# A change to a kernel

A Trainium2 kernel in raw Bass. Each change is traced through the code before it is run; then its result is given, and at the end why.

## The inputs

From the reference program:

~~~python
kernel_name = 'mk_dlrm_tower_d1_rec_r8_303dd6'
~~~

The reference program's inputs, by name, type and shape:

~~~text
dense_ctx: float32 [1024, 16]
ids: int32 [1024, 32]
tbl_0: float32 [12500, 64]
tbl_1: float32 [125000, 64]
tbl_2: float32 [1000, 64]
tbl_3: float32 [12500, 64]
tbl_4: float32 [12500, 64]
tbl_5: float32 [125000, 64]
tbl_6: float32 [12500, 64]
tbl_7: float32 [125000, 64]
tbl_8: float32 [1000, 64]
tbl_9: float32 [1000, 64]
tbl_10: float32 [1000, 64]
tbl_11: float32 [1000, 64]
tbl_12: float32 [1250, 64]
tbl_13: float32 [1000, 64]
tbl_14: float32 [1250, 64]
tbl_15: float32 [12500, 64]
tbl_16: float32 [1250, 64]
tbl_17: float32 [1000, 64]
tbl_18: float32 [12500, 64]
tbl_19: float32 [1250, 64]
tbl_20: float32 [12500, 64]
tbl_21: float32 [12500, 64]
tbl_22: float32 [1250, 64]
tbl_23: float32 [1000, 64]
tbl_24: float32 [1250, 64]
tbl_25: float32 [1250, 64]
tbl_26: float32 [1000, 64]
tbl_27: float32 [1000, 64]
tbl_28: float32 [1000, 64]
tbl_29: float32 [1000, 64]
tbl_30: float32 [1000, 64]
tbl_31: float32 [1000, 64]
W_top1: float32 [512, 512]
b_top1: float32 [512]
W_top2: float32 [512, 256]
b_top2: float32 [256]
W_top3: float32 [256, 1]
L0_rec_kernel: float32 [64, 496, 64]
~~~

## The kernel

This version passes the check below.

~~~python
from contextlib import ExitStack
import numpy as np
import concourse.bass as bass
from concourse import mybir
F32 = mybir.dt.float32
I32 = mybir.dt.int32
ALU = mybir.AluOpType
ACT = mybir.ActivationFunctionType
AX_X = mybir.AxisListType.X
P = 128
FIELDS = 32
EMBED = 64
BATCH = 1024
DENSE = 16
HID1, HID2 = 512, 256
TILES = BATCH // P
PAIRS = FIELDS * (FIELDS - 1) // 2
HALVES = 2
SLOTS = 8
BANK = SLOTS * EMBED
GROUPS = 4
GROUP = FIELDS // GROUPS
GROUP_PAIRS = GROUP // 2
def full(m, c):
    return [(m, SLOTS * c, SLOTS, 0)]
def ragged(a):
    m, i = GROUP_PAIRS * a, SLOTS * a
    return [(m + 1, i, 3, 0), (m + 2, i, 5, 3)], [(m, i, 1, 0), (m + 3, i, 7, 1)]
def plan_blocks():
    order = ["SS", "STSTSS", "TSTSTSTSTS", "TSTTSTTSTTSTTS"]
    blocks = []
    for a in range(GROUPS):
        x, y = ragged(a)
        fulls = [full(GROUP_PAIRS * a + d, c) for d in range(GROUP_PAIRS) for c in range(a)]
        turned = [fulls.pop(0) for _ in range(order[a].count("T"))]
        straight = [x, *fulls, y]
        blocks += [(turned.pop(0), True) if kind == "T" else (straight.pop(0), False) for kind in order[a]]
    return blocks
PLAN = plan_blocks()
BLOCKS = [b for b, _ in PLAN]
TURNED = [t for _, t in PLAN]
NB = len(BLOCKS)
NT = sum(TURNED)
NS = NB - NT
T_INDEX = [sum(TURNED[:n]) for n in range(NB)]
S_INDEX = [n - T_INDEX[n] for n in range(NB)]
TURNED_AT = [n for n in range(NB) if TURNED[n]]
GROUP_OF = [max(m for m, _, _, _ in b) // GROUP_PAIRS for b in BLOCKS]
FIRST = [GROUP_OF.index(g) for g in range(GROUPS)]
LOW = SLOTS // 2
ON_DVE = 4
USLOTS = 3
SRING = 5
TRING = 10
EMBS = 3
def places(n):
    out = []
    for half in range(HALVES):
        for m, i0, w, at in BLOCKS[n]:
            out += [(half * SLOTS + at + d, i0 + d, 2 * m + half) for d in range(w) if i0 + d < 2 * m + half]
    return out
def act_slots(n):
    return [s for s, _, _ in places(n) if s < HALVES * SLOTS - ON_DVE]
ACT_COLUMN = [sum(len(act_slots(k)) for k in range(n) if not TURNED[k]) for n in range(NB)]
ON_ACT = sum(len(act_slots(n)) for n in range(NB) if not TURNED[n])
STRAIGHT = ON_ACT + NS * ON_DVE
S_CHUNKS = (STRAIGHT + DENSE) // P
T_CHUNKS = NT * HALVES * SLOTS // P
CHUNKS = S_CHUNKS + T_CHUNKS
QUAD = 32
SUMS = P // 2
assert (STRAIGHT + DENSE) % P == 0 and (NT * HALVES * SLOTS) % P == 0 and CHUNKS == 4
assert FIRST == sorted(FIRST)
def sum_place(g):
    return g // SUMS, QUAD * (g % (P // QUAD)), g % SUMS // (P // QUAD)
def pair_row(i, j):
    return i * (2 * FIELDS - i - 1) // 2 + j - i - 1
def w1_rows():
    straight = [n for n in range(NB) if not TURNED[n]]
    rows = [pair_row(i, j) for n in straight for s, i, j in places(n) if s in act_slots(n)]
    rows += [pair_row(i, j) for n in straight for s, i, j in places(n) if s not in act_slots(n)]
    rows += range(PAIRS, PAIRS + DENSE)
    rows += [None] * (T_CHUNKS * P)
    for n in range(NB):
        if TURNED[n]:
            (m, i0, _, _), = BLOCKS[n]
            for half in range(HALVES):
                for d in range(SLOTS):
                    chunk, quad, place = sum_place((T_INDEX[n] * HALVES + half) * LOW + d // 2)
                    rows[(S_CHUNKS + chunk) * P + quad + 2 * place + d % 2] = pair_row(i0 + d, 2 * m + half)
    return rows
K_PER_LOAD = 2
CHUNK = NT // T_CHUNKS
HALF = CHUNK // 2
LATE_SUMS_AT = (0, 2)
MLP_AT = {5: "spread", 8: "hidden1", 11: "hidden2", 13: "logit"}
SUMS_AT = (20, 22)
TURN_AT = {24: 0, 26: 1, 28: 2, 30: 3}
def bank_steps():
    steps = []
    for t in range(TILES):
        for n in range(NB):
            if t == 0 and n in FIRST:
                steps.append((f"turn{FIRST.index(n)}", 0))
            if t > 0 and n == LATE_SUMS_AT[1]:
                steps.append(("sums1", t - 1))
            if t > 0 and n in MLP_AT:
                steps.append((MLP_AT[n], t - 1))
            if n == SUMS_AT[1]:
                steps.append(("sums0", t))
            if t + 1 < TILES and n in TURN_AT:
                steps.append((f"turn{TURN_AT[n]}", t + 1))
    return steps + [(step, TILES - 1) for step in ("sums1", *MLP_AT.values())]
BANK_STEP = {step: at for at, step in enumerate(bank_steps())}
READY = {step: at for at, step in enumerate((s for s in bank_steps() if "sums" not in s[0]), 1)}
def build(nc, ids, tables, k_pairs, dense, w1, b1, w2, b2, w3, ident, pick, out):
    with ExitStack() as ctx:
        def sb(name, shape, dt=F32):
            return ctx.enter_context(nc.sbuf_tensor(name, shape, dt))
        def sem(name):
            return ctx.enter_context(nc.semaphore(name))
        k_sb = sb("k_sb", [P, NB * BANK])
        emb = [sb(f"emb{u}", [P, FIELDS * EMBED]) for u in range(EMBS)]
        emb_t = [sb(f"emb_t{u}", [P, FIELDS // 2, P]) for u in range(2)]
        prod_s = [sb(f"prod_s{s}", [P, HALVES * BANK]) for s in range(SRING)]
        prod_t = [sb(f"prod_t{s}", [P, HALVES * BANK]) for s in range(TRING)]
        h0 = [sb(f"h0_{t}", [P, STRAIGHT + DENSE]) for t in range(TILES)]
        h0_t = sb("h0_t", [P, 4, P])
        h1_t = sb("h1_t", [P, 4, P])
        h2_t = sb("h2_t", [P, 2, P])
        y_row = sb("y_row", [1, BATCH])
        w1_sb = sb("w1_sb", [P, 4, HID1])
        w2_sb = sb("w2_sb", [P, 4, HID2])
        w3_sb = sb("w3_sb", [P, 2])
        b1_sb = sb("b1_sb", [P, 4])
        b2_sb = sb("b2_sb", [P, 2])
        id_sb = sb("id_sb", [P, P])
        pick_sb = sb("pick_sb", [P, 62])
        ids_sb = sb("ids_sb", [P, TILES, FIELDS], I32)
        u_ps = [ctx.enter_context(nc.psum_tensor(f"u_ps{s}", [P, HALVES * BANK], F32)) for s in range(USLOTS)]
        side_ps = ctx.enter_context(nc.psum_tensor("side_ps", [P, 4, P], F32))
        acc_ps = ctx.enter_context(nc.psum_tensor("acc_ps", [P, 2, 2 * P], F32))
        ids_loaded = sem("ids_loaded")
        id_loaded = sem("id_loaded")
        weights_loaded = sem("weights_loaded")
        dense_loaded = sem("dense_loaded")
        gathered = [[sem(f"gathered{b}_{g}") for g in range(GROUPS)] for b in range(EMBS)]
        k_loaded = [sem(f"k_loaded{c}") for c in range(NB // K_PER_LOAD)]
        u_ready = sem("u_ready")
        multiplied = sem("multiplied")
        summed_v = sem("summed_v")
        summed_a = sem("summed_a")
        acc_copied = sem("acc_copied")
        picked = sem("picked")
        side_ready = sem("side_ready")
        side_copied = sem("side_copied")
        stored = sem("stored")
        block = ctx.enter_context(nc.Block())
        @block.gpsimd
        def _(pool):
            pool.wait_ge(ids_loaded, 16)
            for t in range(TILES):
                if t >= EMBS:
                    pool.wait_ge(multiplied, (t - EMBS + 1) * NB)
                for f in range(FIELDS):
                    nc.gpsimd.indirect_dma_start(
                        emb[t % EMBS][:, f * EMBED:(f + 1) * EMBED], None, tables[f],
                        bass.IndirectOffsetOnAxis(ap=ids_sb[:, t, f:f + 1], axis=0),
                    ).then_inc(gathered[t % EMBS][f // GROUP], 16)
        @block.sync
        def _(sp):
            sp.dma_start(ids_sb[:], ids.rearrange("(t p) f -> p t f", p=P)).then_inc(ids_loaded, 16)
            sp.dma_start(id_sb[:], ident).then_inc(id_loaded, 16)
            for c in range(NB // K_PER_LOAD):
                cols = slice(c * K_PER_LOAD * BANK, (c + 1) * K_PER_LOAD * BANK)
                sp.dma_start(k_sb[:, cols], k_pairs[:, cols]).then_inc(k_loaded[c], 16)
                if c == 3:
                    sp.dma_start(pick_sb[:], pick).then_inc(id_loaded, 16)
            for t in range(TILES):
                sp.dma_start(h0[t][:, STRAIGHT:], dense[bass.ts(t, P), :]).then_inc(dense_loaded, 16)
            sp.dma_start(w1_sb[:], w1.rearrange("(c p) n -> p c n", p=P)).then_inc(weights_loaded, 16)
            sp.dma_start(w2_sb[:], w2.rearrange("(c p) n -> p c n", p=P)).then_inc(weights_loaded, 16)
            sp.dma_start(w3_sb[:], w3).then_inc(weights_loaded, 16)
            sp.dma_start(b1_sb[:], b1).then_inc(weights_loaded, 16)
            sp.dma_start(b2_sb[:], b2).then_inc(weights_loaded, 16)
            for t in range(TILES):
                sp.wait_ge(side_copied, BANK_STEP["logit", t] + 1)
                sp.dma_start(out[:, bass.ts(t, P)], y_row[:, bass.ts(t, P)]).then_inc(stored, 16)
            sp.wait_ge(stored, 16 * TILES)
        @block.scalar
        def _(act):
            def copy_turned(t, g):
                act.wait_ge(side_ready, READY[f"turn{g}", t])
                if t >= 2:
                    act.wait_ge(multiplied, (t - 1) * NB)
                nc.scalar.activation(emb_t[t % 2][:, g * GROUP_PAIRS:(g + 1) * GROUP_PAIRS], side_ps[:], ACT.Copy,
                                     ).then_inc(side_copied, 1)
            def sum_block(t, n):
                act.wait_ge(multiplied, t * NB + n + 1)
                product = prod_s[(t * NS + S_INDEX[n]) % SRING]
                for at, s in enumerate(act_slots(n)):
                    slot = product[:, s * EMBED:(s + 1) * EMBED]
                    column = ACT_COLUMN[n] + at
                    last = nc.scalar.activation(slot, slot, ACT.Copy, accum_out=acc_ps[:, t % 2, column:column + 1])
                last.then_inc(summed_a, 1)
            def copy_acc(t):
                act.wait_ge(summed_a, (t + 1) * NS)
                nc.scalar.activation(h0[t][:, :ON_ACT], acc_ps[:, t % 2, :ON_ACT], ACT.Copy).then_inc(acc_copied, 1)
            def copy_sums(t, chunk):
                act.wait_ge(picked, t * NT + (chunk + 1) * CHUNK)
                nc.scalar.activation(h0_t[:, S_CHUNKS + chunk], side_ps[:, 0], ACT.Copy).then_inc(side_copied, 1)
            def mlp_step(t, step):
                act.wait_ge(side_ready, READY[step, t])
                if step == "spread":
                    last = nc.scalar.activation(h0_t[:, :S_CHUNKS], side_ps[:, :S_CHUNKS], ACT.Copy)
                elif step == "hidden1":
                    for m in range(4):
                        last = nc.scalar.activation(h1_t[:, m], side_ps[:, m], ACT.Relu, bias=b1_sb[:, m:m + 1])
                elif step == "hidden2":
                    for m in range(2):
                        last = nc.scalar.activation(h2_t[:, m], side_ps[:, m], ACT.Relu, bias=b2_sb[:, m:m + 1])
                else:
                    last = nc.scalar.activation(y_row[:, bass.ts(t, P)], side_ps[0:1, 0], ACT.Copy)
                last.then_inc(side_copied, 1)
            for t in range(TILES):
                if t == 1:
                    act.wait_ge(weights_loaded, 80)
                for n in range(NB):
                    if t == 0 and n in FIRST:
                        copy_turned(0, FIRST.index(n))
                    if t > 0 and n == 1:
                        copy_acc(t - 1)
                    if t > 0 and n == LATE_SUMS_AT[1]:
                        copy_sums(t - 1, 1)
                    if t > 0 and n in MLP_AT:
                        mlp_step(t - 1, MLP_AT[n])
                    if n == SUMS_AT[1]:
                        copy_sums(t, 0)
                    if t + 1 < TILES and n in TURN_AT:
                        copy_turned(t + 1, TURN_AT[n])
                    if not TURNED[n]:
                        sum_block(t, n)
            copy_acc(TILES - 1)
            copy_sums(TILES - 1, 1)
            for step in MLP_AT.values():
                mlp_step(TILES - 1, step)
        @block.vector
        def _(dve):
            def multiply(t, n):
                dve.wait_ge(u_ready, t * NB + n + 1)
                u = u_ps[(t * NB + n) % USLOTS][:].rearrange("p (h x) -> p h x", h=HALVES)
                if TURNED[n]:
                    at = t * NT + T_INDEX[n]
                    if at >= TRING:
                        dve.wait_ge(picked, at - TRING + 1)
                    (_, i0, _, _), = BLOCKS[n]
                    low = emb_t[t % 2][:, i0 // 2:i0 // 2 + LOW, :].rearrange("p k b -> p (k b)")
                    last = nc.vector.tensor_tensor(
                        prod_t[at % TRING][:].rearrange("p (h x) -> p h x", h=HALVES), u,
                        low.unsqueeze(1).to_broadcast([P, HALVES, BANK]), ALU.mult)
                else:
                    at = t * NS + S_INDEX[n]
                    if at >= SRING:
                        dve.wait_ge(summed_a, at - SRING + 1)
                        dve.wait_ge(summed_v, at - SRING + 1)
                    product = prod_s[at % SRING][:].rearrange("p (h x) -> p h x", h=HALVES)
                    for _, i0, w, s in BLOCKS[n]:
                        cols = slice(s * EMBED, (s + w) * EMBED)
                        low = emb[t % EMBS][:, i0 * EMBED:(i0 + w) * EMBED]
                        last = nc.vector.tensor_tensor(
                            product[:, :, cols], u[:, :, cols],
                            low.unsqueeze(1).to_broadcast([P, HALVES, w * EMBED]), ALU.mult)
                last.then_inc(multiplied, 1)
            def sum_block(t, n):
                dve.wait_ge(multiplied, t * NB + n + 1)
                product = prod_s[(t * NS + S_INDEX[n]) % SRING]
                cols = slice((HALVES * SLOTS - ON_DVE) * EMBED, HALVES * SLOTS * EMBED)
                column = ON_ACT + S_INDEX[n] * ON_DVE
                nc.vector.tensor_reduce(h0[t][:, column:column + ON_DVE],
                                        product[:, cols].rearrange("p (n e) -> p n e", e=EMBED), AX_X, ALU.add,
                                        ).then_inc(summed_v, 1)
            for t in range(TILES):
                for n in range(NB):
                    multiply(t, n)
                    if n > 0 and not TURNED[n - 1]:
                        sum_block(t, n - 1)
                if not TURNED[NB - 1]:
                    sum_block(t, NB - 1)
        @block.tensor
        def _(pe):
            def side_free(step, t):
                if BANK_STEP[step, t] > 0:
                    pe.wait_ge(side_copied, BANK_STEP[step, t])
            def turn_group(t, g):
                pe.wait_ge(gathered[t % EMBS][g], 16 * GROUP * (t // EMBS + 1))
                side_free(f"turn{g}", t)
                for d in range(GROUP_PAIRS):
                    m = GROUP_PAIRS * g + d
                    last = nc.tensor.transpose(side_ps[:, d], emb[t % EMBS][:, 2 * m * EMBED:(2 * m + 2) * EMBED],
                                               id_sb[:])
                last.then_inc(side_ready, 1)
            def block_u(t, n):
                at = t * NB + n
                pe.wait_ge(side_copied, BANK_STEP[f"turn{GROUP_OF[n]}", t] + 1)
                if at >= USLOTS:
                    pe.wait_ge(multiplied, at - USLOTS + 1)
                if t == 0:
                    pe.wait_ge(k_loaded[n // K_PER_LOAD], 16)
                u = u_ps[at % USLOTS]
                for m, _, w, s in BLOCKS[n]:
                    if TURNED[n]:
                        for d in range(LOW):
                            for half in range(HALVES):
                                rows = slice(half * EMBED, (half + 1) * EMBED)
                                last = nc.tensor.matmul(
                                    u[:, half * BANK + d * P:half * BANK + (d + 1) * P],
                                    k_sb[rows, n * BANK + d * P:n * BANK + (d + 1) * P],
                                    emb_t[t % 2][rows, m], start=True, stop=True)
                        continue
                    for half in range(HALVES):
                        rows = slice(half * EMBED, (half + 1) * EMBED)
                        last = nc.tensor.matmul(
                            u[:, half * BANK + s * EMBED:half * BANK + (s + w) * EMBED],
                            emb_t[t % 2][rows, m],
                            k_sb[rows, n * BANK + s * EMBED:n * BANK + (s + w) * EMBED], start=True, stop=True)
                last.then_inc(u_ready, 1)
            def pick_sums(t, chunk, half):
                if half == 0:
                    side_free(f"sums{chunk}", t)
                for b in range(half * HALF, (half + 1) * HALF):
                    at = t * NT + chunk * CHUNK + b
                    pe.wait_ge(multiplied, t * NB + TURNED_AT[chunk * CHUNK + b] + 1)
                    for d in range(HALVES * LOW):
                        _, quad, place = sum_place(b * HALVES * LOW + d)
                        last = nc.tensor.matmul(side_ps[quad:quad + QUAD, 0],
                                                pick_sb[:, 30 - 2 * place:62 - 2 * place],
                                                prod_t[at % TRING][:, d * P:(d + 1) * P],
                                                start=(place == 0), stop=(place == QUAD // 2 - 1))
                    last.then_inc(picked, 1)
            def mlp_step(t, step):
                side_free(step, t)
                if step == "spread":
                    pe.wait_ge(summed_v, (t + 1) * NS)
                    pe.wait_ge(acc_copied, t + 1)
                    for c in range(S_CHUNKS):
                        last = nc.tensor.transpose(side_ps[:, c], h0[t][:, c * P:(c + 1) * P], id_sb[:])
                elif step == "hidden1":
                    for m in range(4):
                        for c in range(4):
                            last = nc.tensor.matmul(side_ps[:, m], w1_sb[:, c, m * P:(m + 1) * P], h0_t[:, c],
                                                    start=(c == 0), stop=(c == 3))
                elif step == "hidden2":
                    for m in range(2):
                        for c in range(4):
                            last = nc.tensor.matmul(side_ps[:, m], w2_sb[:, c, m * P:(m + 1) * P], h1_t[:, c],
                                                    start=(c == 0), stop=(c == 3))
                else:
                    for c in range(2):
                        last = nc.tensor.matmul(side_ps[0:1, 0], w3_sb[:, c:c + 1], h2_t[:, c],
                                                start=(c == 0), stop=(c == 1))
                last.then_inc(side_ready, 1)
            pe.wait_ge(id_loaded, 32)
            for t in range(TILES):
                if t == 1:
                    pe.wait_ge(weights_loaded, 80)
                    pe.wait_ge(dense_loaded, 16 * TILES)
                for n in range(NB):
                    if t == 0 and n in FIRST:
                        turn_group(0, FIRST.index(n))
                    block_u(t, n)
                    if t > 0 and n in LATE_SUMS_AT:
                        pick_sums(t - 1, 1, LATE_SUMS_AT.index(n))
                    if t > 0 and n in MLP_AT:
                        mlp_step(t - 1, MLP_AT[n])
                    if n in SUMS_AT:
                        pick_sums(t, 0, SUMS_AT.index(n))
                    if t + 1 < TILES and n in TURN_AT:
                        turn_group(t + 1, TURN_AT[n])
            for half in range(2):
                pick_sums(TILES - 1, 1, half)
            for step in MLP_AT.values():
                mlp_step(TILES - 1, step)
def by_partition(v):
    return np.ascontiguousarray(np.asarray(v).reshape(-1, P).T)
def k_by_block(k):
    order = np.full((HALVES, NB, SLOTS), PAIRS)
    for n in range(NB):
        for s, i, j in places(n):
            order[s // SLOTS, n, s % SLOTS] = pair_row(i, j)
    padded = np.concatenate([k, np.zeros((EMBED, 1, EMBED), k.dtype)], axis=1)
    return np.concatenate([padded[:, order[half].reshape(-1)].reshape(EMBED, -1) for half in range(HALVES)])
def kernel(**inputs):
    import concourse.bacc as bacc
    from concourse.bass_utils import run_bass_kernel_spmd
    pick = np.zeros((P, 62), np.float32)
    pick[:EMBED, 30] = 1
    pick[EMBED:, 31] = 1
    arrays = {
        "ids": np.asarray(inputs["ids"]),
        "k_pairs": np.ascontiguousarray(k_by_block(np.asarray(inputs["L0_rec_kernel"]))),
        "dense": np.asarray(inputs["dense_ctx"]),
        "w1": np.asarray(inputs["W_top1"])[w1_rows()],
        "b1": by_partition(inputs["b_top1"]),
        "w2": np.asarray(inputs["W_top2"]),
        "b2": by_partition(inputs["b_top2"]),
        "w3": by_partition(inputs["W_top3"]),
        "ident": np.eye(P, dtype=np.float32),
        "pick": pick,
    }
    for f in range(FIELDS):
        arrays[f"tbl_{f}"] = np.asarray(inputs[f"tbl_{f}"])
    nc = bacc.Bacc("TRN2", target_bir_lowering=False, num_devices=1)
    ap = {n: nc.dram_tensor(n, a.shape, mybir.dt.from_np(a.dtype), kind="ExternalInput").ap()
          for n, a in arrays.items()}
    out = nc.dram_tensor("out", (1, BATCH), F32, kind="ExternalOutput").ap()
    build(nc, ap["ids"], [ap[f"tbl_{f}"] for f in range(FIELDS)], ap["k_pairs"], ap["dense"],
          ap["w1"], ap["b1"], ap["w2"], ap["b2"], ap["w3"], ap["ident"], ap["pick"], out)
    r = run_bass_kernel_spmd(nc, [arrays], core_ids=[0])
    return r.results[0]["out"].reshape(BATCH, 1)
~~~

## The check

Each version is built for the chip and then run in the instruction-level simulator with its race detector on. The run must end, and the outputs must be finite and agree with the reference within bounds. A version can fail by a data race, a semaphore race, a deadlock, NaN or inf, wrong values, a read of memory that it has not written, or a refusal by the build. The simulator fills memory that was never written with NaN and refuses most reads of bytes that still belong to an earlier tile.

## Change 1, to the kernel above

~~~diff
--- before.py
+++ after.py
@@ -27,14 +27,13 @@
     m, i = GROUP_PAIRS * a, SLOTS * a
     return [(m + 1, i, 3, 0), (m + 2, i, 5, 3)], [(m, i, 1, 0), (m + 3, i, 7, 1)]
 def plan_blocks():
-    order = ["SS", "STSTSS", "TSTSTSTSTS", "TSTTSTTSTTSTTS"]
+    order = ["SS", "TSSTSS", "TSTTSTSTSS", "TSTTSTSTTSTTTS"]
     blocks = []
     for a in range(GROUPS):
         x, y = ragged(a)
         fulls = [full(GROUP_PAIRS * a + d, c) for d in range(GROUP_PAIRS) for c in range(a)]
-        turned = [fulls.pop(0) for _ in range(order[a].count("T"))]
-        straight = [x, *fulls, y]
-        blocks += [(turned.pop(0), True) if kind == "T" else (straight.pop(0), False) for kind in order[a]]
+        blocks += zip([*fulls[:2 * a], x, *fulls[2 * a:], y], [kind == "T" for kind in order[a]], strict=True)
+    assert all(len(b) == 1 and b[0][2] == SLOTS for b, turned in blocks if turned)
     return blocks
 PLAN = plan_blocks()
 BLOCKS = [b for b, _ in PLAN]
@@ -45,13 +44,15 @@
 T_INDEX = [sum(TURNED[:n]) for n in range(NB)]
 S_INDEX = [n - T_INDEX[n] for n in range(NB)]
 TURNED_AT = [n for n in range(NB) if TURNED[n]]
-GROUP_OF = [max(m for m, _, _, _ in b) // GROUP_PAIRS for b in BLOCKS]
-FIRST = [GROUP_OF.index(g) for g in range(GROUPS)]
+FIRST_PARTS = [(0, 4), (4, 6), (6, 8), (8, 10), (10, 12), (12, 14), (14, 16)]
+PARTS = [(0, 8), (8, 16)]
+PART_OF = [next(p for p, (_, stop) in enumerate(FIRST_PARTS) if max(m for m, _, _, _ in b) < stop) for b in BLOCKS]
+FIRST = [PART_OF.index(p) for p in range(len(FIRST_PARTS))]
 LOW = SLOTS // 2
 ON_DVE = 4
 USLOTS = 3
 SRING = 5
-TRING = 10
+TRING = 11
 EMBS = 3
 def places(n):
     out = []
@@ -70,49 +71,47 @@
 QUAD = 32
 SUMS = P // 2
 assert (STRAIGHT + DENSE) % P == 0 and (NT * HALVES * SLOTS) % P == 0 and CHUNKS == 4
-assert FIRST == sorted(FIRST)
+assert PART_OF == sorted(PART_OF)
 def sum_place(g):
     return g // SUMS, QUAD * (g % (P // QUAD)), g % SUMS // (P // QUAD)
 def pair_row(i, j):
     return i * (2 * FIELDS - i - 1) // 2 + j - i - 1
 def w1_rows():
-    straight = [n for n in range(NB) if not TURNED[n]]
-    rows = [pair_row(i, j) for n in straight for s, i, j in places(n) if s in act_slots(n)]
-    rows += [pair_row(i, j) for n in straight for s, i, j in places(n) if s not in act_slots(n)]
-    rows += range(PAIRS, PAIRS + DENSE)
-    rows += [None] * (T_CHUNKS * P)
+    rows = [None] * (T_CHUNKS * P)
     for n in range(NB):
         if TURNED[n]:
             (m, i0, _, _), = BLOCKS[n]
             for half in range(HALVES):
                 for d in range(SLOTS):
                     chunk, quad, place = sum_place((T_INDEX[n] * HALVES + half) * LOW + d // 2)
-                    rows[(S_CHUNKS + chunk) * P + quad + 2 * place + d % 2] = pair_row(i0 + d, 2 * m + half)
-    return rows
+                    rows[chunk * P + quad + 2 * place + d % 2] = pair_row(i0 + d, 2 * m + half)
+    straight = [n for n in range(NB) if not TURNED[n]]
+    rows += [pair_row(i, j) for n in straight for s, i, j in places(n) if s in act_slots(n)]
+    rows += [pair_row(i, j) for n in straight for s, i, j in places(n) if s not in act_slots(n)]
+    return rows + list(range(PAIRS, PAIRS + DENSE))
 K_PER_LOAD = 2
-CHUNK = NT // T_CHUNKS
-HALF = CHUNK // 2
-LATE_SUMS_AT = (0, 2)
-MLP_AT = {5: "spread", 8: "hidden1", 11: "hidden2", 13: "logit"}
-SUMS_AT = (20, 22)
-TURN_AT = {24: 0, 26: 1, 28: 2, 30: 3}
-def bank_steps():
-    steps = []
+K_WITH_PART = [4, 6, 8, 10, 12, 14, 16]
+TURN_AT = {24: 0, 28: 1}
+def slot_uses():
+    uses = []
     for t in range(TILES):
         for n in range(NB):
             if t == 0 and n in FIRST:
-                steps.append((f"turn{FIRST.index(n)}", 0))
-            if t > 0 and n == LATE_SUMS_AT[1]:
-                steps.append(("sums1", t - 1))
-            if t > 0 and n in MLP_AT:
-                steps.append((MLP_AT[n], t - 1))
-            if n == SUMS_AT[1]:
-                steps.append(("sums0", t))
+                uses.append(("turn", 0, FIRST.index(n)))
+            uses.append(("u", t, n))
             if t + 1 < TILES and n in TURN_AT:
-                steps.append((f"turn{TURN_AT[n]}", t + 1))
-    return steps + [(step, TILES - 1) for step in ("sums1", *MLP_AT.values())]
-BANK_STEP = {step: at for at, step in enumerate(bank_steps())}
-READY = {step: at for at, step in enumerate((s for s in bank_steps() if "sums" not in s[0]), 1)}
+                uses.append(("turn", t + 1, TURN_AT[n]))
+    return uses
+SLOT_USE = {use: at for at, use in enumerate(slot_uses())}
+TURNS = {use: at for at, use in enumerate((u for u in slot_uses() if u[0] == "turn"), 1)}
+def used(t, n):
+    return SLOT_USE["u", t, n] + 1
+def turned_by(t, n):
+    return TURNS["turn", t, PART_OF[n] if t == 0 else PARTS_BY[n]]
+PARTS_BY = [0 if max(m for m, _, _, _ in b) < PARTS[0][1] else 1 for b in BLOCKS]
+CHUNK = NT // T_CHUNKS
+SPREAD_AT, HIDDEN1_AT, HIDDEN2_AT, SUMS_AT = 6, 10, 14, 21
+STEPS = 4
 def build(nc, ids, tables, k_pairs, dense, w1, b1, w2, b2, w3, ident, pick, out):
     with ExitStack() as ctx:
         def sb(name, shape, dt=F32):
@@ -125,7 +124,7 @@
         prod_s = [sb(f"prod_s{s}", [P, HALVES * BANK]) for s in range(SRING)]
         prod_t = [sb(f"prod_t{s}", [P, HALVES * BANK]) for s in range(TRING)]
         h0 = [sb(f"h0_{t}", [P, STRAIGHT + DENSE]) for t in range(TILES)]
-        h0_t = sb("h0_t", [P, 4, P])
+        h0_t = sb("h0_t", [P, CHUNKS, P])
         h1_t = sb("h1_t", [P, 4, P])
         h2_t = sb("h2_t", [P, 2, P])
         y_row = sb("y_row", [1, BATCH])
@@ -140,42 +139,62 @@
         u_ps = [ctx.enter_context(nc.psum_tensor(f"u_ps{s}", [P, HALVES * BANK], F32)) for s in range(USLOTS)]
         side_ps = ctx.enter_context(nc.psum_tensor("side_ps", [P, 4, P], F32))
         acc_ps = ctx.enter_context(nc.psum_tensor("acc_ps", [P, 2, 2 * P], F32))
+        first_ids_loaded = sem("first_ids_loaded")
         ids_loaded = sem("ids_loaded")
         id_loaded = sem("id_loaded")
+        pick_loaded = sem("pick_loaded")
         weights_loaded = sem("weights_loaded")
         dense_loaded = sem("dense_loaded")
-        gathered = [[sem(f"gathered{b}_{g}") for g in range(GROUPS)] for b in range(EMBS)]
+        first_gathered = [sem(f"first_gathered{p}") for p in range(len(FIRST_PARTS))]
+        gathered = [[sem(f"gathered{b}_{p}") for p in range(len(PARTS))] for b in range(EMBS)]
         k_loaded = [sem(f"k_loaded{c}") for c in range(NB // K_PER_LOAD)]
-        u_ready = sem("u_ready")
-        multiplied = sem("multiplied")
+        slot_filled = sem("slot_filled")
+        slot_emptied = sem("slot_emptied")
+        turned = sem("turned")
         summed_v = sem("summed_v")
         summed_a = sem("summed_a")
         acc_copied = sem("acc_copied")
         picked = sem("picked")
-        side_ready = sem("side_ready")
+        mlp_mm = sem("mlp_mm")
+        logit_mm = sem("logit_mm")
         side_copied = sem("side_copied")
+        y_copied = sem("y_copied")
         stored = sem("stored")
         block = ctx.enter_context(nc.Block())
         @block.gpsimd
         def _(pool):
-            pool.wait_ge(ids_loaded, 16)
-            for t in range(TILES):
+            pool.wait_ge(first_ids_loaded, 16)
+            for t in range(TILES):
+                if t == 1:
+                    pool.wait_ge(ids_loaded, 16)
                 if t >= EMBS:
-                    pool.wait_ge(multiplied, (t - EMBS + 1) * NB)
+                    pool.wait_ge(slot_emptied, used(t - EMBS, NB - 1))
                 for f in range(FIELDS):
+                    if t == 0:
+                        part = next(p for p, (_, stop) in enumerate(FIRST_PARTS) if f < 2 * stop)
+                        arrived = first_gathered[part]
+                    else:
+                        arrived = gathered[t % EMBS][f // (2 * PARTS[0][1])]
                     nc.gpsimd.indirect_dma_start(
                         emb[t % EMBS][:, f * EMBED:(f + 1) * EMBED], None, tables[f],
                         bass.IndirectOffsetOnAxis(ap=ids_sb[:, t, f:f + 1], axis=0),
-                    ).then_inc(gathered[t % EMBS][f // GROUP], 16)
+                    ).then_inc(arrived, 16)
         @block.sync
         def _(sp):
-            sp.dma_start(ids_sb[:], ids.rearrange("(t p) f -> p t f", p=P)).then_inc(ids_loaded, 16)
+            by_tile = ids.rearrange("(t p) f -> p t f", p=P)
+            sp.dma_start(ids_sb[:, 0], by_tile[:, 0]).then_inc(first_ids_loaded, 16)
             sp.dma_start(id_sb[:], ident).then_inc(id_loaded, 16)
-            for c in range(NB // K_PER_LOAD):
-                cols = slice(c * K_PER_LOAD * BANK, (c + 1) * K_PER_LOAD * BANK)
-                sp.dma_start(k_sb[:, cols], k_pairs[:, cols]).then_inc(k_loaded[c], 16)
-                if c == 3:
-                    sp.dma_start(pick_sb[:], pick).then_inc(id_loaded, 16)
+            sp.dma_start(ids_sb[:, 1:], by_tile[:, 1:]).then_inc(ids_loaded, 16)
+            c = 0
+            for p, stop in enumerate(K_WITH_PART):
+                while c < stop:
+                    if c == 1 or (c > 1 and c == K_WITH_PART[p - 1]):
+                        first, last = FIRST_PARTS[p]
+                        sp.wait_ge(first_gathered[p], 16 * 2 * (last - first))
+                    cols = slice(c * K_PER_LOAD * BANK, (c + 1) * K_PER_LOAD * BANK)
+                    sp.dma_start(k_sb[:, cols], k_pairs[:, cols]).then_inc(k_loaded[c], 16)
+                    c += 1
+            sp.dma_start(pick_sb[:], pick).then_inc(pick_loaded, 16)
             for t in range(TILES):
                 sp.dma_start(h0[t][:, STRAIGHT:], dense[bass.ts(t, P), :]).then_inc(dense_loaded, 16)
             sp.dma_start(w1_sb[:], w1.rearrange("(c p) n -> p c n", p=P)).then_inc(weights_loaded, 16)
@@ -184,19 +203,13 @@
             sp.dma_start(b1_sb[:], b1).then_inc(weights_loaded, 16)
             sp.dma_start(b2_sb[:], b2).then_inc(weights_loaded, 16)
             for t in range(TILES):
-                sp.wait_ge(side_copied, BANK_STEP["logit", t] + 1)
+                sp.wait_ge(y_copied, t + 1)
                 sp.dma_start(out[:, bass.ts(t, P)], y_row[:, bass.ts(t, P)]).then_inc(stored, 16)
             sp.wait_ge(stored, 16 * TILES)
         @block.scalar
         def _(act):
-            def copy_turned(t, g):
-                act.wait_ge(side_ready, READY[f"turn{g}", t])
-                if t >= 2:
-                    act.wait_ge(multiplied, (t - 1) * NB)
-                nc.scalar.activation(emb_t[t % 2][:, g * GROUP_PAIRS:(g + 1) * GROUP_PAIRS], side_ps[:], ACT.Copy,
-                                     ).then_inc(side_copied, 1)
             def sum_block(t, n):
-                act.wait_ge(multiplied, t * NB + n + 1)
+                act.wait_ge(slot_emptied, used(t, n))
                 product = prod_s[(t * NS + S_INDEX[n]) % SRING]
                 for at, s in enumerate(act_slots(n)):
                     slot = product[:, s * EMBED:(s + 1) * EMBED]
@@ -206,49 +219,61 @@
             def copy_acc(t):
                 act.wait_ge(summed_a, (t + 1) * NS)
                 nc.scalar.activation(h0[t][:, :ON_ACT], acc_ps[:, t % 2, :ON_ACT], ACT.Copy).then_inc(acc_copied, 1)
-            def copy_sums(t, chunk):
-                act.wait_ge(picked, t * NT + (chunk + 1) * CHUNK)
-                nc.scalar.activation(h0_t[:, S_CHUNKS + chunk], side_ps[:, 0], ACT.Copy).then_inc(side_copied, 1)
-            def mlp_step(t, step):
-                act.wait_ge(side_ready, READY[step, t])
-                if step == "spread":
-                    last = nc.scalar.activation(h0_t[:, :S_CHUNKS], side_ps[:, :S_CHUNKS], ACT.Copy)
-                elif step == "hidden1":
-                    for m in range(4):
-                        last = nc.scalar.activation(h1_t[:, m], side_ps[:, m], ACT.Relu, bias=b1_sb[:, m:m + 1])
-                elif step == "hidden2":
-                    for m in range(2):
-                        last = nc.scalar.activation(h2_t[:, m], side_ps[:, m], ACT.Relu, bias=b2_sb[:, m:m + 1])
-                else:
-                    last = nc.scalar.activation(y_row[:, bass.ts(t, P)], side_ps[0:1, 0], ACT.Copy)
+            def copy_first_sums(t):
+                act.wait_ge(picked, t * NT + CHUNK)
+                if t > 0:
+                    copy_logit(t - 1)
+                nc.scalar.activation(h0_t[:, 0], side_ps[:, 0], ACT.Copy).then_inc(side_copied, 1)
+            def copy_spread(t):
+                act.wait_ge(mlp_mm, 3 * t + 1)
+                nc.scalar.activation(h0_t[:, 1:], side_ps[:, :3], ACT.Copy).then_inc(side_copied, 1)
+            def hidden1(t):
+                act.wait_ge(mlp_mm, 3 * t + 2)
+                for m in range(4):
+                    last = nc.scalar.activation(h1_t[:, m], side_ps[:, m], ACT.Relu, bias=b1_sb[:, m:m + 1])
                 last.then_inc(side_copied, 1)
+            def hidden2(t):
+                act.wait_ge(mlp_mm, 3 * t + 3)
+                for m in range(2):
+                    last = nc.scalar.activation(h2_t[:, m], side_ps[:, m], ACT.Relu, bias=b2_sb[:, m:m + 1])
+                last.then_inc(side_copied, 1)
+            def copy_logit(t):
+                act.wait_ge(logit_mm, t + 1)
+                nc.scalar.activation(y_row[:, bass.ts(t, P)], side_ps[0:1, 1], ACT.Copy).then_inc(y_copied, 1)
             for t in range(TILES):
                 if t == 1:
                     act.wait_ge(weights_loaded, 80)
                 for n in range(NB):
-                    if t == 0 and n in FIRST:
-                        copy_turned(0, FIRST.index(n))
-                    if t > 0 and n == 1:
-                        copy_acc(t - 1)
-                    if t > 0 and n == LATE_SUMS_AT[1]:
-                        copy_sums(t - 1, 1)
-                    if t > 0 and n in MLP_AT:
-                        mlp_step(t - 1, MLP_AT[n])
-                    if n == SUMS_AT[1]:
-                        copy_sums(t, 0)
-                    if t + 1 < TILES and n in TURN_AT:
-                        copy_turned(t + 1, TURN_AT[n])
                     if not TURNED[n]:
                         sum_block(t, n)
+                    if t > 0 and n == 0:
+                        copy_acc(t - 1)
+                    if t > 0 and n == SPREAD_AT:
+                        copy_spread(t - 1)
+                    if t > 0 and n == HIDDEN1_AT:
+                        hidden1(t - 1)
+                    if t > 0 and n == HIDDEN2_AT:
+                        hidden2(t - 1)
+                    if n == SUMS_AT:
+                        copy_first_sums(t)
             copy_acc(TILES - 1)
-            copy_sums(TILES - 1, 1)
-            for step in MLP_AT.values():
-                mlp_step(TILES - 1, step)
+            copy_spread(TILES - 1)
+            hidden1(TILES - 1)
+            hidden2(TILES - 1)
+            copy_logit(TILES - 1)
         @block.vector
         def _(dve):
+            def copy_turned(t, part):
+                at = SLOT_USE["turn", t, part]
+                dve.wait_ge(slot_filled, at + 1)
+                first, last = FIRST_PARTS[part] if t == 0 else PARTS[part]
+                turned_half = u_ps[at % USLOTS][:].rearrange("p (h m b) -> p m h b", h=HALVES, b=P // 2)
+                nc.vector.tensor_copy(emb_t[t % 2][:, first:last, :].rearrange("p m (h b) -> p m h b", h=HALVES),
+                                      turned_half[:, :last - first]).then_inc(slot_emptied, 1)
             def multiply(t, n):
-                dve.wait_ge(u_ready, t * NB + n + 1)
-                u = u_ps[(t * NB + n) % USLOTS][:].rearrange("p (h x) -> p h x", h=HALVES)
+                at = SLOT_USE["u", t, n]
+                dve.wait_ge(slot_filled, at + 1)
+                u = u_ps[at % USLOTS][:].rearrange("p (h x) -> p h x", h=HALVES)
                 if TURNED[n]:
                     at = t * NT + T_INDEX[n]
                     if at >= TRING:
@@ -270,9 +295,9 @@
                         last = nc.vector.tensor_tensor(
                             product[:, :, cols], u[:, :, cols],
                             low.unsqueeze(1).to_broadcast([P, HALVES, w * EMBED]), ALU.mult)
-                last.then_inc(multiplied, 1)
+                last.then_inc(slot_emptied, 1)
             def sum_block(t, n):
-                dve.wait_ge(multiplied, t * NB + n + 1)
+                dve.wait_ge(slot_emptied, used(t, n))
                 product = prod_s[(t * NS + S_INDEX[n]) % SRING]
                 cols = slice((HALVES * SLOTS - ON_DVE) * EMBED, HALVES * SLOTS * EMBED)
                 column = ON_ACT + S_INDEX[n] * ON_DVE
@@ -281,32 +306,43 @@
                                         ).then_inc(summed_v, 1)
             for t in range(TILES):
                 for n in range(NB):
+                    if t == 0 and n in FIRST:
+                        copy_turned(0, FIRST.index(n))
                     multiply(t, n)
+                    if t + 1 < TILES and n in TURN_AT:
+                        copy_turned(t + 1, TURN_AT[n])
                     if n > 0 and not TURNED[n - 1]:
                         sum_block(t, n - 1)
                 if not TURNED[NB - 1]:
                     sum_block(t, NB - 1)
         @block.tensor
         def _(pe):
-            def side_free(step, t):
-                if BANK_STEP[step, t] > 0:
-                    pe.wait_ge(side_copied, BANK_STEP[step, t])
-            def turn_group(t, g):
-                pe.wait_ge(gathered[t % EMBS][g], 16 * GROUP * (t // EMBS + 1))
-                side_free(f"turn{g}", t)
-                for d in range(GROUP_PAIRS):
-                    m = GROUP_PAIRS * g + d
-                    last = nc.tensor.transpose(side_ps[:, d], emb[t % EMBS][:, 2 * m * EMBED:(2 * m + 2) * EMBED],
-                                               id_sb[:])
-                last.then_inc(side_ready, 1)
+            def slot_free(at):
+                if at >= USLOTS:
+                    pe.wait_ge(slot_emptied, at - USLOTS + 1)
+                return u_ps[at % USLOTS]
+            def turn_part(t, part):
+                if t == 0:
+                    first, last = FIRST_PARTS[part]
+                    pe.wait_ge(first_gathered[part], 16 * 2 * (last - first))
+                else:
+                    first, last = PARTS[part]
+                    fills = t // EMBS if t % EMBS == 0 else t // EMBS + 1
+                    pe.wait_ge(gathered[t % EMBS][part], 16 * 2 * (last - first) * fills)
+                u = slot_free(SLOT_USE["turn", t, part])
+                for m in range(first, last):
+                    for half in range(HALVES):
+                        rows = slice(half * P // 2, (half + 1) * P // 2)
+                        at = half * BANK + (m - first) * P // 2
+                        done = nc.tensor.transpose(u[:, at:at + P // 2],
+                                                   emb[t % EMBS][rows, 2 * m * EMBED:(2 * m + 2) * EMBED],
+                                                   id_sb[rows, rows])
+                done.then_inc(slot_filled, 1)
             def block_u(t, n):
-                at = t * NB + n
-                pe.wait_ge(side_copied, BANK_STEP[f"turn{GROUP_OF[n]}", t] + 1)
-                if at >= USLOTS:
-                    pe.wait_ge(multiplied, at - USLOTS + 1)
+                pe.wait_ge(slot_emptied, SLOT_USE["turn", t, PART_OF[n] if t == 0 else PARTS_BY[n]] + 1)
+                u = slot_free(SLOT_USE["u", t, n])
                 if t == 0:
                     pe.wait_ge(k_loaded[n // K_PER_LOAD], 16)
-                u = u_ps[at % USLOTS]
                 for m, _, w, s in BLOCKS[n]:
                     if TURNED[n]:
                         for d in range(LOW):
@@ -323,13 +359,11 @@
                             u[:, half * BANK + s * EMBED:half * BANK + (s + w) * EMBED],
                             emb_t[t % 2][rows, m],
                             k_sb[rows, n * BANK + s * EMBED:n * BANK + (s + w) * EMBED], start=True, stop=True)
-                last.then_inc(u_ready, 1)
-            def pick_sums(t, chunk, half):
-                if half == 0:
-                    side_free(f"sums{chunk}", t)
-                for b in range(half * HALF, (half + 1) * HALF):
+                last.then_inc(slot_filled, 1)
+            def pick_sums(t, chunk):
+                for b in range(CHUNK):
                     at = t * NT + chunk * CHUNK + b
-                    pe.wait_ge(multiplied, t * NB + TURNED_AT[chunk * CHUNK + b] + 1)
+                    pe.wait_ge(slot_emptied, used(t, TURNED_AT[chunk * CHUNK + b]))
                     for d in range(HALVES * LOW):
                         _, quad, place = sum_place(b * HALVES * LOW + d)
                         last = nc.tensor.matmul(side_ps[quad:quad + QUAD, 0],
@@ -337,49 +371,61 @@
                                                 prod_t[at % TRING][:, d * P:(d + 1) * P],
                                                 start=(place == 0), stop=(place == QUAD // 2 - 1))
                     last.then_inc(picked, 1)
-            def mlp_step(t, step):
-                side_free(step, t)
-                if step == "spread":
-                    pe.wait_ge(summed_v, (t + 1) * NS)
-                    pe.wait_ge(acc_copied, t + 1)
-                    for c in range(S_CHUNKS):
-                        last = nc.tensor.transpose(side_ps[:, c], h0[t][:, c * P:(c + 1) * P], id_sb[:])
-                elif step == "hidden1":
-                    for m in range(4):
-                        for c in range(4):
-                            last = nc.tensor.matmul(side_ps[:, m], w1_sb[:, c, m * P:(m + 1) * P], h0_t[:, c],
-                                                    start=(c == 0), stop=(c == 3))
-                elif step == "hidden2":
-                    for m in range(2):
-                        for c in range(4):
-                            last = nc.tensor.matmul(side_ps[:, m], w2_sb[:, c, m * P:(m + 1) * P], h1_t[:, c],
-                                                    start=(c == 0), stop=(c == 3))
-                else:
-                    for c in range(2):
-                        last = nc.tensor.matmul(side_ps[0:1, 0], w3_sb[:, c:c + 1], h2_t[:, c],
-                                                start=(c == 0), stop=(c == 1))
-                last.then_inc(side_ready, 1)
-            pe.wait_ge(id_loaded, 32)
+            def spread(t):
+                pe.wait_ge(side_copied, STEPS * t + 1)
+                pick_sums(t, 1)
+                pe.wait_ge(summed_v, (t + 1) * NS)
+                pe.wait_ge(acc_copied, t + 1)
+                for c in range(S_CHUNKS):
+                    last = nc.tensor.transpose(side_ps[:, 1 + c], h0[t][:, c * P:(c + 1) * P], id_sb[:])
+                last.then_inc(mlp_mm, 1)
+            def hidden1(t):
+                pe.wait_ge(side_copied, STEPS * t + 2)
+                for m in range(4):
+                    for c in range(4):
+                        last = nc.tensor.matmul(side_ps[:, m], w1_sb[:, c, m * P:(m + 1) * P], h0_t[:, c],
+                                                start=(c == 0), stop=(c == 3))
+                last.then_inc(mlp_mm, 1)
+            def hidden2(t):
+                pe.wait_ge(side_copied, STEPS * t + 3)
+                for m in range(2):
+                    for c in range(4):
+                        last = nc.tensor.matmul(side_ps[:, m], w2_sb[:, c, m * P:(m + 1) * P], h1_t[:, c],
+                                                start=(c == 0), stop=(c == 3))
+                last.then_inc(mlp_mm, 1)
+            def logit(t):
+                pe.wait_ge(side_copied, STEPS * t + 4)
+                for c in range(2):
+                    last = nc.tensor.matmul(side_ps[0:1, 1], w3_sb[:, c:c + 1], h2_t[:, c],
+                                            start=(c == 0), stop=(c == 1))
+                last.then_inc(logit_mm, 1)
+            pe.wait_ge(id_loaded, 16)
             for t in range(TILES):
                 if t == 1:
                     pe.wait_ge(weights_loaded, 80)
                     pe.wait_ge(dense_loaded, 16 * TILES)
                 for n in range(NB):
                     if t == 0 and n in FIRST:
-                        turn_group(0, FIRST.index(n))
+                        turn_part(0, FIRST.index(n))
                     block_u(t, n)
-                    if t > 0 and n in LATE_SUMS_AT:
-                        pick_sums(t - 1, 1, LATE_SUMS_AT.index(n))
-                    if t > 0 and n in MLP_AT:
-                        mlp_step(t - 1, MLP_AT[n])
-                    if n in SUMS_AT:
-                        pick_sums(t, 0, SUMS_AT.index(n))
+                    if t > 0 and n == SPREAD_AT:
+                        spread(t - 1)
+                    if t > 0 and n == HIDDEN1_AT:
+                        hidden1(t - 1)
+                    if t > 0 and n == HIDDEN2_AT:
+                        hidden2(t - 1)
+                    if n == SUMS_AT:
+                        if t > 0:
+                            logit(t - 1)
+                        else:
+                            pe.wait_ge(pick_loaded, 16)
+                        pick_sums(t, 0)
                     if t + 1 < TILES and n in TURN_AT:
-                        turn_group(t + 1, TURN_AT[n])
-            for half in range(2):
-                pick_sums(TILES - 1, 1, half)
-            for step in MLP_AT.values():
-                mlp_step(TILES - 1, step)
+                        turn_part(t + 1, TURN_AT[n])
+            spread(TILES - 1)
+            hidden1(TILES - 1)
+            hidden2(TILES - 1)
+            logit(TILES - 1)
 def by_partition(v):
     return np.ascontiguousarray(np.asarray(v).reshape(-1, P).T)
 def k_by_block(k):
~~~

### Trace

1. The hunks in order.
- `plan_blocks`: new order strings; blocks are zipped in pair order.
- `FIRST_PARTS`, `PARTS`, `PART_OF`, `FIRST`: they replace the groups. `TRING` goes from 10 to 11.
- `w1_rows`: turned rows come first.
- `slot_uses`, `SLOT_USE`, `used`, `PARTS_BY`: transposes share the `u_ps` ring.
- New semaphores: `slot_filled`, `slot_emptied`, `turned`, `mlp_mm`, `logit_mm`, `y_copied`, `first_gathered`, `first_ids_loaded`, `pick_loaded`.
- Pool: waits and gather semaphores. SP: ids split, K loads paced by gathers.
- ACT: `copy_turned` leaves; the MLP copies are rewritten over `side_ps`.
- DVE: gains `copy_turned`.
- PE: `turn_part` with K=64 transposes, `spread`, `hidden1`, `hidden2`, `logit`.

2. Does the zip give equal lengths and legal turned blocks? Group a has 4a fulls plus x and y: 2, 6, 10, 14, which are the string lengths. x sits at index 2a: a=1 "TSSTSS"[2]=S, a=2 "TSTTSTSTSS"[4]=S, a=3 "TSTTSTSTTSTTTS"[6]=S. Every y is last and S, so the assert holds. T counts are 0, 2, 5, 9, so NT=16 and NS=16. Turned blocks hold 256 of the 496 pairs, so STRAIGHT=240, and 240+16=256 gives S_CHUNKS=2, T_CHUNKS=2.

3. Is `PART_OF` sorted? Blocks 0-1 have part 0. Blocks 2,3 (m=4,5) have part 1. x of a=1 has max m 6, part 2, as do m=6,7. The pattern continues, giving FIRST=[0,2,4,8,12,18,24]. Sorted, with every part present.

4. Weight order. `h0_t[:, 0]` takes chunk 0. `h0_t[:, 1:]` takes `side_ps[:, :3]`: chunk 1 in slot 0, then straight chunks 0 and 1 from `side_ps[:, 1 + c]`. `w1_rows` gives 256 turned rows, then ACT columns, DVE columns, dense. They match.

5. Slot ring. Both `slot_uses` and the PE order are turn (t=0), u, next tile's turn. DVE runs `copy_turned(0,..)`, `multiply`, `copy_turned(t+1,..)`. Each use increments `slot_filled` and `slot_emptied` once. First trip: turn(0,0)=use 0, u(0,0)=1, u(0,1)=2, turn(0,1)=3, which waits `slot_emptied >= 1`. `used` is use+1, so u(0,0) is seen at 2. Last trip: 256 blocks + 7 + 14 turns = 277 uses, each u waiting for use at-3. One engine increments each semaphore, so no mixed counts.

6. Is the new transpose legal and right? Rows 0-63 or 64-127 of `emb`, 128 columns, identity `id_sb[rows, rows]` of 64x64, output [128,64] fp32. Both operands start in the same row tile. Could two row tiles hit one bank? The Trainium skill's PSUM page says different row tiles must not access one bank together. The offset `half * BANK + (m - first) * P // 2` puts half 0 in bank 0 of the slot and half 1 in bank 1; at most 8*64=512 columns fill each. The hazard closes there.
`copy_turned` reads `p (h m b) -> p m h b`, m=8, only `[:, :last - first]`, so a two-pair part reads only written columns. Batch halves land at b 0-63 and 64-127 of `emb_t`.

7. DVE now writes `emb_t` and DVE reads it in turned multiplies. The vector page warns that a same-engine read after write is not safe unaided. `multiply` waits `slot_filled` for its block; `block_u` first waits `slot_emptied` for its part's turn. That makes a semaphore round trip through PE. The low pairs lie in an earlier or equal part, so they are covered.
Overwrite: turn(t+1) fills `emb_t[(t+1)%2]`, last read in tile t-1. PE's in-order matmuls precede the `slot_filled` that DVE awaits.

8. Gathers. First parts: 8 fields need 128, 4 fields need 64; waits are 16*2*(last-first). Later halves: 16 fields, 256 per fill. Buffer 0 is filled at t=3 and t=6 under `gathered[0]`: fills 1 and 2, as `t // EMBS`. t=1: 1, t=4: 2, t=7: 3. Reuse waits `used(t - EMBS, NB - 1)`, after the previous transposes and multiplies, so increments cannot overtake the wait.

9. SP pacing. c=0 loads unconditionally, c=1 waits part 0, c=4 part 1, c=6 part 2, up to c=14 part 6. Pool at t=0 needs only `first_ids_loaded`, issued first. The remaining ids are issued before any SP wait. No cycle. `pick_sb` has its own semaphore, waited at t=0, n=21, before the first pick; `id_loaded >= 16` now covers one DMA. The ids split writes disjoint columns.

10. Does TRING=11 deadlock with late picks? TURNED_AT=[2,5,8,10,11,13,15,18,20,21,23,25,26,28,29,30]. Index k of tile t waits `picked >= 16t+k-10`. Before `spread(t-1)`, after block 6, picked is 16t-8; block 6 needs only earlier slots, and even k=2 needs 16t-8. Before the n=21 picks, picked is 16t; k=7 needs 16t-3, k=9 16t-1, k=10 16t. Afterwards it is 16t+8, and k=15 needs 16t+5. The next tile's k=0 needs 16t+6. No stall.

11. Could PE and ACT block each other? `copy_acc(t-1)` follows only block 0. ACT's `copy_spread` follows block 6, issued by PE before `spread`. Hidden1 at 10 and hidden2 at 14 also follow `block_u` of that index. `copy_first_sums` at 21 needs PE's picks, which need product 18 and hidden2's copy from ACT at 14. DVE's straight ring waits only on sums ahead of these. No cycle.

12. `side_ps` bank. `side_copied` per tile: first sums 4t+1, spread 4t+2, hidden1 4t+3, hidden2 4t+4. PE waits 4t+1 before chunk 1, +2 before hidden1, +3 before hidden2, +4 before logit. `mlp_mm` is 3t+1, 3t+2, 3t+3. `picked` for first sums is 16t+8.
Question: `logit(t-1)` writes slot 1, then `pick_sums(t, 0)` starts groups in the same bank. Is the logit lost or read during a PE write? Start clears bits, not data; picks write slot 0 only. ACT waits `picked` before `copy_logit`, so PE is quiet. The next PE write waits for the first-sums copy, which comes after the logit copy on ACT's strict FIFO. It closes.
Pick groups: each quadrant starts at place 0 and stops at place 15 with nothing of another group between.

13. Other WAR cases. `h0_t[:, 0]` of t is written after ACT saw `mlp_mm` past hidden1(t-1). `h2_t` of t is rewritten after `logit_mm` t. `y_row` is stored after `y_copied`. `acc_ps` alternates by t%2.

14. Space. SBUF: k 65536, emb 24576, emb_t 16384, prod_s 20480, prod_t 45056, h0 8192, h0_t/h1_t/h2_t 5120, y 4096, w1/w2 12288, the rest 1816: 203544 of about 212,800 bytes. PSUM: 3*2+1+1=8 banks.

15. Weighing. No fault was found. The riskiest new access is the DVE write of `emb_t` read back by DVE; `pe.wait_ge(slot_emptied, SLOT_USE["turn", ...] + 1)` with the multiply's `slot_filled` wait orders it. The shared logit/pick bank comes second, closed by the `picked` wait. The remaining risk is a rule about the half-height fp32 transpose. The forecast is a pass.

Verdict before the run: it passes the check (chance of passing: 88 in 100).

### Result

The version passed the check.

## Why change 1 passed

A near version failed with a data race:

~~~text
PsumBankConflict: PSUM bank conflict (core 0): Activation READ(side_ps) and the earlier PE WRITE(side_ps) both use PSUM bank 6, partitions 0-31, and nothing orders them: the earlier instruction is PE instruction #573 and engine Activation is only synchronized with PE instructions through #512.
Prior Instruction I-4555 :  PE Matmult out=[dt.float32@side_ps_set:[[512, 32], [1, 128]]] in=[dt.float32@prod_t1_set+512:[[1024, 128], [1, 128]], dt.float32@pick_sb_set:[[62, 128], [1, 32]]] start_tensor_calc=False stop_tensor_calc=True tile_size=(128, 32) tile_position=(0, 0) 
[cut]
~~~

From that version to this one:

~~~diff
--- before.py
+++ after.py
@@ -222,4 +222,6 @@
             def copy_first_sums(t):
                 act.wait_ge(picked, t * NT + CHUNK)
+                if t > 0:
+                    copy_logit(t - 1)
                 nc.scalar.activation(h0_t[:, 0], side_ps[:, 0], ACT.Copy).then_inc(side_copied, 1)
             def copy_spread(t):
@@ -254,6 +256,4 @@
                         hidden2(t - 1)
                     if n == SUMS_AT:
-                        if t > 0:
-                            copy_logit(t - 1)
                         copy_first_sums(t)
             copy_acc(TILES - 1)
~~~

The weakest place is `side_ps`, a single PSUM bank. At n == 21 PE issues `logit(t - 1)` into `side_ps[0:1, 1]` and goes straight on to `pick_sums(t, 0)`, which writes `side_ps[quad:quad + QUAD, 0]`. No PE wait for the logit copy stands between them.

In the near version ACT called `copy_logit(t - 1)` first, behind only `logit_mm`, so the read could meet the picks. The message names a PE write in bank 6, partitions 0-31, reading `prod_t1_set+512`. That fits `pick_sums(1, 0)` with b=7, d=4: (16+7) % 11 = 1, 4*128 = 512, place 15. The ACT read is likely `copy_logit(0)`.

Here `act.wait_ge(picked, t * NT + CHUNK)` comes before `copy_logit(t - 1)`. All picks have then completed, and PE's next write to the bank, in `spread(t)`, waits `side_copied >= STEPS * t + 1`. That increment comes from the copy ACT issues after the logit copy. The logit value survives because the picks write other columns, and start clears bits, not data.

The deciding rule is in the message and in the Trainium skill's PSUM page: two engines may not touch one bank and quadrant at once, even at different columns. The earlier kernel had `side_free` wait on `side_copied` before every reuse.

The trace in hindsight. The forecast was right. Step 12 decided it: it asked about exactly this pair, logit copy against picks, and closed it with the `picked` wait and the later `side_copied` wait. The recounts hold: 277 slot uses, the `FIRST` and `TURNED_AT` lists, the picked margins of step 10, 203544 bytes and 8 PSUM banks. The pass settles, for the simulator, the doubt left in step 15 about the half-height fp32 transpose; a chip run is not run.

To carry over. When a change drops a wait between two PE writers of one PSUM bank, check that each reader on another engine waits for the last PE write issued before it, not only for the write that made its data, and that PE's next write waits for that reader.
